# A change to a kernel

A Trainium2 kernel in raw Bass. Each change is traced through the code before it is run; then its result is given, and at the end why.

## The inputs

From the reference program:

~~~python
kernel_name = 'mk_hybrid_d2_jaxref_r4_2a8d07'
~~~

The reference program's inputs, by name, type and shape:

~~~text
L0_attn_a_x: float32 [2, 2048, 256]
L0_attn_a_W_in: float32 [256, 512]
L0_attn_a_W_xproj: float32 [256, 128]
L0_attn_a_W_dt: float32 [64, 256]
L0_attn_a_b_dt: float32 [256]
L0_attn_a_W_out: float32 [256, 256]
L0_attn_a_b_out: float32 [256]
L0_attn_a_W_res: float32 [256, 32]
L0_attn_a_A_log: float32 [16]
L0_attn_b_attn_W: float32 [256, 512]
L0_attn_b_attn_b: float32 [512]
L0_attn_b_freq_W: float32 [512, 64]
L0_attn_b_freq_b: float32 [64]
L0_attn_b_out_W: float32 [128, 256]
L0_attn_b_out_b: float32 [256]
L0_attn_b_proj_W: float32 [256, 256]
L0_attn_b_proj_b: float32 [256]
L0_attn_b_identity: float32 [256]
L0_ffn_slot_init: float32 [64, 256]
L0_ffn_w1: float32 [512, 128]
L0_ffn_b1: float32 [128]
L0_ffn_w2: float32 [128, 64]
L0_ffn_b2: float32 [64]
L0_ffn_tau: float32 [1]
L0_ffn_Wih: float32 [768, 256]
L0_ffn_Whh: float32 [768, 256]
L0_ffn_bih: float32 [768]
L0_ffn_bhh: float32 [768]
L0_ffn_wq: float32 [256, 64]
L0_ffn_bq: float32 [64]
L0_ffn_wk: float32 [256, 64]
L0_ffn_bk: float32 [64]
L0_ffn_wv: float32 [256, 256]
L0_ffn_bv: float32 [256]
L0_ffn_ln_g: float32 [256]
L0_ffn_ln_b: float32 [256]
L0_ffn_wvp: float32 [256, 256]
L0_ffn_bvp: float32 [256]
L0_ffn_wo: float32 [256, 256]
L0_ffn_bo: float32 [256]
L1_attn_a_W_in: float32 [1024, 256]
L1_attn_a_conv_w: float32 [512, 4]
L1_attn_a_conv_b: float32 [512]
L1_attn_a_k_ssm: float32 [512, 1024]
L1_attn_a_D_skip: float32 [512]
L1_attn_a_W_out: float32 [256, 512]
L1_attn_b_Wq: float32 [256, 256]
L1_attn_b_Wk: float32 [256, 256]
L1_attn_b_Wv: float32 [256, 256]
L1_attn_b_Wo: float32 [256, 256]
L1_ffn_W1: float32 [1024, 256]
L1_ffn_b1: float32 [1024]
L1_ffn_W2: float32 [256, 1024]
L1_ffn_b2: float32 [256]
~~~

## The kernel

This version passes the check below. Parts that the changes do not touch are left out, as marked.

~~~python
import numpy as np
from contextlib import ExitStack
import concourse.bass as bass
from concourse import mybir
F32 = mybir.dt.float32
I32 = mybir.dt.int32
ACT = mybir.ActivationFunctionType
ALU = mybir.AluOpType
AX = mybir.AxisListType
P = 128
B, T, D = 2, 2048, 256
NT = B * T // P
# ... lines 13 to 27 left out
    def sb(self, name, shape, dt=F32):
        return self.stack.enter_context(self.nc.sbuf_tensor(f"{self.name}_{name}", shape, dt))
    def ps(self, name, shape):
        return self.stack.enter_context(self.nc.psum_tensor(f"{self.name}_{name}", shape, F32))
    def sem(self, name):
        self.sems.append(self.nc.alloc_semaphore(f"{self.name}_{name}"))
        return self.sems[-1]
# ... lines 35 to 59 left out
def layernorm_phase(nc, env, name, natural=None):
    G, U = 4, 8
    x, xnT = env["x"], env["xnT"]
    with Phase(nc, name) as ph:
# ... lines 64 to 81 left out
        with nc.Block() as block:
            @block.vector
            def _(dve):
# ... lines 85 to 91 left out
                with dve.Fori(0, turns) as i:
                    for s in range(2):
# ... lines 94 to 99 left out
                        for g in range(G):
                            nc.vector.tensor_scalar(xn[:, s, g, :], x[:, bass.ds((i * 2 + s) * G + g, 1), :],
                                                    mvs[:, s, g, 0:1], mvs[:, s, g, 1:2],
                                                    ALU.subtract, ALU.mult).then_inc(xn_done, 1)
# ... lines 104 to 139 left out
N, R = 16, 64
# ... lines 141 to 148 left out
def scan_inputs_phase(nc, env):
# ... lines 150 to 153 left out
    with Phase(nc, "prep") as ph:
# ... lines 155 to 189 left out
        with nc.Block() as block:
# ... lines 191 to 208 left out
            def _(pool):
# ... lines 210 to 212 left out
                for k in range(KD):
                    for c in range(2):
                        for q, src in ((c, w_xp[:, k, R + c:R + 2 * N:2]), (2 + c, w_res[:, k, c:2 * N:2]),
                                       (4 + c, w_xp[:, k, R + 2 * N + c:R + 4 * N:2])):
                            nc.gpsimd.tensor_copy(w_rep[:, k, q, :, :], src.unsqueeze(2).to_broadcast([P, N, E])).then_inc(rep_done, 1)
# ... lines 218 to 342 left out
def scan_phase(nc, env):
# ... lines 344 to 352 left out
    with Phase(nc, "scan") as ph:
# ... lines 354 to 364 left out
        r2, n2, rsq, R, th2, nh, lm, dl, mag, ru, F, cm = (
            ph.sb(n, [P, J]) for n in ("r2", "n2", "rsq", "R", "th2", "nh", "lm", "dl", "mag", "ru", "F", "cm"))
# ... lines 367 to 377 left out
        y_out, left, cleared, taken = ph.sem("y_out"), ph.sem("left"), ph.sem("cleared"), ph.sem("taken")
        counts = [{who: ph.sem(f"{who}_steps{par}") for who in STEPS} for par in range(2)]
        DMAS = B * E
        def after(engine, who, name, par, k):
            if k < 0:
                par, k = 1 - par, CS - 1
            engine.wait_ge(counts[par][who], k * len(STEPS[who][0]) + STEPS[who][0].index(name) + 1)
        def before_step_0(engine, who):
            order, first = STEPS[who]
            engine.sem_inc(counts[1][who], FINAL[who] - (len(order) - order.index(first)))
        def leave(engine, k):
            if k == 1:
                engine.sem_inc(left, 1)
        def following(par, k):
            return (par, k + 1) if k < CS - 1 else (1 - par, 0)
        with nc.Block() as block:
            @block.sync
            def _(sp):
# ... lines 396 to 398 left out
                a_src = ins["L0_attn_a_A_log"].unsqueeze(1).to_broadcast([N, E])
                for b in range(B):
                    sp.dma_start(a_log[b * N * E:(b + 1) * N * E, :], a_src).then_inc(const, 16)
                def load(par, t0):
                    for b in range(B):
                        for e in range(E):
                            src = scratch[b, bass.ds(t0, CS), e * 2 * J:(e + 1) * 2 * J].unsqueeze(0).to_broadcast([N, CS, 2 * J])
# ... lines 406 to 409 left out
                with sp.Fori(0, NCH // CHUNKS) as i:
                    for q in range(CHUNKS):
# ... lines 412 to 415 left out
                        sp.sem_inc(taken, 1)
# ... lines 417 to 426 left out
            def _(pe):
                pe.wait_ge(const, 16 * 5)
                pe.wait_ge(start, 3)
                def carrier(par, slot):
                    for q in range(4):
                        rows = slice(32 * q, 32 * q + 32)
# ... lines 433 to 443 left out
                with pe.Fori(0, NCH // CHUNKS) as i:
                    for q in range(CHUNKS):
# ... lines 446 to 448 left out
                        pe.sem_inc(taken, 1)
# ... lines 450 to 463 left out
            def _(act):
# ... lines 465 to 505 left out
                with act.Fori(0, NCH // CHUNKS) as i:
                    for q in range(CHUNKS):
                        par, n = q % 2, i * CHUNKS + q
                        act.wait_ge(cleared, (n + 1) * CLEARS)
                        act.sem_inc(taken, 1)
# ... lines 511 to 538 left out
            def _(dve):
# ... lines 540 to 548 left out
                def after_state(par, k, slot):
# ... lines 550 to 558 left out
                    stt(sem, dl[:, :], alpha[:, (k + 1) % 2, :], 1.0, lm[:, :], ALU.subtract, ALU.mult)
# ... lines 560 to 565 left out
                    tt(sem, V[:, :, :], hb[:, slot, 0:2, :], F[:, :].unsqueeze(1).to_broadcast([P, 2, J]), ALU.mult)
                def output(par, t0, k):
                    t, cols = k + 1 - YS, slice(4 * (k + 1 - YS), 4 * (k + 1))
# ... lines 569 to 580 left out
                nc.vector.tensor_copy(hb[:, 1, 2, :], h_start[:, 0:1].to_broadcast([P, J])).then_inc(sem, 1)
                dve.wait_ge(h_ready, 1)
                nc.vector.tensor_copy(hb[:, 1, 1, :], h_start[:, 1:2].to_broadcast([P, J])).then_inc(sem, 1)
# ... lines 584 to 587 left out
                with dve.Fori(0, NCH // CHUNKS) as i:
                    for q in range(CHUNKS):
# ... lines 590 to 592 left out
                        dve.sem_inc(taken, 1)
                        for k in range(CS):
# ... lines 595 to 610 left out
                            if k == CS - 1:
                                dve.wait_ge(dma_in[nxt], (i * (CHUNKS // 2) + (q + 1) // 2 + 1) * (DMAS * 16))
                                dve.wait_ge(tab_in, n + 2)
                                dve.sem_inc(taken, 1)
# ... lines 615 to 621 left out
                            for comp in range(2):
                                after(dve, "dve", f"uw{comp}", par, k)
                                stt(sem, hb[:, slot, 2 - comp, :], R[:, :], 0.5, uw[:, comp, :], ALU.subtract, ALU.mult, accum_out=hs[:, comp:comp + 1])
# ... lines 625 to 677 left out
class Chain:
    def __init__(self, sem, names):
        self.sem, self.names = sem, names.split()
    def after(self, engine, name):
        engine.wait_ge(self.sem, self.names.index(name) + 1)
    def before(self, engine, name):
        if self.names.index(name):
            engine.wait_ge(self.sem, self.names.index(name))
# ... lines 686 to 689 left out
def rows(ap, n=P):
    return row(ap).to_broadcast([n, ap.shape[0]])
def k_tiles(ap):
    return ap.rearrange("(k p) e -> p k e", p=P)
def route_phase(nc, env, name):
    ins, xnT, xn, alphaT = env["ins"], env["xnT"], env["xn"], env["alphaT"]
    G = 4
    with Phase(nc, name) as ph:
# ... lines 698 to 714 left out
        total = ph.sb("total", [P, 2, G])
# ... lines 716 to 729 left out
        taken = ph.sem("taken")
        chain = Chain(first, "abs_tau tau mean mean_copied bias bias1")
        turns_a, turns_b = NT // G // 2, TB // G // 2
        with nc.Block() as block:
# ... lines 734 to 754 left out
            def _(pe):
# ... lines 756 to 784 left out
                for b in range(B):
                    nc.tensor.matmul(p_s[b][0:SLOTS, 0:D + 1], zeros[:, 0:SLOTS], zeros[:, :], start=True, stop=False)
                    with pe.Fori(0, turns_b) as i:
                        for s in range(2):
# ... lines 789 to 795 left out
                            pe.sem_inc(taken, 1)
# ... lines 797 to 831 left out
            def _(dve):
# ... lines 833 to 845 left out
                for b in range(B):
                    with dve.Fori(0, turns_b) as i:
                        for s in range(2):
                            n = b * (TB // G) + i * 2 + s
                            dve.wait_ge(lg_done, n + 1)
                            dve.sem_inc(taken, 1)
# ... lines 852 to 859 left out
                            for g in range(G):
                                nc.vector.scalar_tensor_tensor(picked[:, s, g, :], rest[:, s, g, :], 0.5 * NEG, ex[:, s, g, :],
                                                               ALU.is_lt, ALU.mult, accum_out=total[:, s, g:g + 1]).then_inc(picked_done, 1)
                            dve.wait_ge(picked_done, n * G + 3 * G)
                            nc.vector.reciprocal(inv[:, s, :], total[:, s, :]).then_inc(inv_done, 1)
                            dve.wait_ge(inv_done, n + 2)
                            nc.vector.tensor_tensor(alpha[:, s, :, :], picked[:, s, :, :], inv[:, s, :].unsqueeze(2).to_broadcast([P, G, SLOTS]),
# ... lines 867 to 870 left out
def slot_phase(nc, env, name):
# ... lines 872 to 874 left out
    with Phase(nc, name) as ph:
# ... lines 876 to 895 left out
        with nc.Block() as block:
# ... lines 897 to 977 left out
            def _(dve):
# ... lines 979 to 989 left out
                tt("d", t1[:, :], slots[:, :], n_[:, :], ALU.subtract)
# ... lines 991 to 999 left out
                op("yn", lambda: nc.vector.tensor_scalar(yn[:, :], y[:, :], mv[:, 0:1], rstd[:, 0:1], ALU.subtract, ALU.mult))
# ... lines 1001 to 1068 left out
def mix_start_phase(nc, env):
    ins, xnT, parts, mix, mix_bias = env["ins"], env["xnT"], env["parts"], env["mix"], env["mix_bias"]
    with Phase(nc, "mix0") as ph:
# ... lines 1072 to 1085 left out
        q_done, q_copied, f_done, f_copied = ph.sem("q_done"), ph.sem("q_copied"), ph.sem("f_done"), ph.sem("f_copied")
        taken = ph.sem("taken")
        chain = Chain(first, "wide freq wT_p wT prod prod_copied lead bias_p bias_copied")
        DMAS = 4 + 3 * KD + 2 * KD + 2
        with nc.Block() as block:
# ... lines 1091 to 1105 left out
            def _(dve):
                dve.wait_ge(loaded, 16 * DMAS)
                nc.vector.tensor_copy(ob_wide[:, :, :], ob_col[:, :].unsqueeze(2).to_broadcast([P, KD, P])).then_inc(first, 1)
                nc.vector.tensor_tensor(env["freq_bias"][:, :], env["freq_bias"][:, :], half_pi[:, :], ALU.add).then_inc(first, 1)
                chain.before(dve, "bias_p")
                for par in range(2):
                    for b in range(B):
                        nc.vector.tensor_copy(parts[:, par, b, 0:LEAD], lead[:, 0:1].to_broadcast([P, LEAD])).then_inc(filled, 1)
            @block.tensor
            def _(pe):
# ... lines 1116 to 1131 left out
                with pe.Fori(0, NG // 2) as i:
                    for s in range(2):
# ... lines 1134 to 1141 left out
                        pe.wait_ge(f_copied, n + 1)
# ... lines 1143 to 1146 left out
            def _(act):
# ... lines 1148 to 1155 left out
                act.sem_inc(f_copied, 2)
                for b in range(B):
                    with act.Fori(0, NG // B // 2) as i:
                        for s in range(2):
# ... lines 1160 to 1165 left out
                            act.sem_inc(taken, 1)
                            nc.scalar.activation(parts[:, 0, b, bass.ds((i * 2 + s) * GT + LEAD, GT)], p_f[s][:, :], ACT.Copy).then_inc(f_copied, 1)
def mix_levels_phase(nc, env):
# ... lines 1169 to 1171 left out
    with Phase(nc, "mix") as ph:
# ... lines 1173 to 1181 left out
        loaded, taken = ph.sem("loaded"), ph.sem("taken")
# ... lines 1183 to 1186 left out
        with nc.Block() as block:
# ... lines 1188 to 1192 left out
            def _(pe):
                def freqs(level, j, m):
# ... lines 1195 to 1200 left out
                    pe.sem_inc(taken, 1)
# ... lines 1202 to 1214 left out
                with pe.Fori(0, LEVELS) as level:
                    for j in range(NG):
# ... lines 1217 to 1222 left out
                        pe.sem_inc(taken, 1)
# ... lines 1224 to 1227 left out
            def _(act):
# ... lines 1229 to 1242 left out
                with act.Fori(0, LEVELS) as level:
                    for j in range(NG):
# ... lines 1245 to 1253 left out
                        act.sem_inc(taken, 1)
                        nc.scalar.activation(
                            parts[:, :, j // (NG // B), :].rearrange("p r t -> p r t")[:, bass.ds((level + 1) % 2, 1), LEAD + (j % (NG // B)) * GT:LEAD + (j % (NG // B) + 1) * GT],
                            p_t[j % 2][:, :].unsqueeze(1), ACT.Copy).then_inc(parts_done, 1)
            @block.gpsimd
            def _(pool):
                def clamp(j, m):
                    pool.wait_ge(red_done, m * REDUCE + REDUCE)
                    pool.sem_inc(taken, 1)
# ... lines 1263 to 1269 left out
            def _(dve):
                def reduce(j, m):
# ... lines 1272 to 1275 left out
                    nc.vector.tensor_scalar(off[:, s, :], turns[:, s, :], ROUND, -TWO_PI_HI, ALU.subtract, ALU.mult).then_inc(red_done, 1)
# ... lines 1277 to 1391 left out
def ternary_phase(nc, env, name):
    ins, x, xnT = env["ins"], env["x"], env["xnT"]
    GP = GT // P
    with Phase(nc, name) as ph:
# ... lines 1396 to 1400 left out
        hT = ph.sb("hT", [P, FT, GT])
        p_h = [ph.ps(f"p_h{k}", [P, GT]) for k in range(4)]
        p_o = [ph.ps(f"p_o{k}", [P, 512]) for k in range(GP)]
        loaded, first = ph.sem("loaded"), ph.sem("first")
        h_done, relu_done, o_done, added = ph.sem("h_done"), ph.sem("relu_done"), ph.sem("o_done"), ph.sem("added")
        flat = [[w[:, :, :].rearrange("p k f -> p (k f)") for w in ws] for ws in (raw, quant)]
        chain = Chain(first, "abs0 abs1 total scale minus above0 below0 q0 above1 below1 q1")
        with nc.Block() as block:
            @block.sync
            def _(sp):
                sp.dma_start(raw[0][:, :, :], k_tiles(ins["c_W1T"])).then_inc(loaded, 16)
                sp.dma_start(raw[1][:, :, :], k_tiles(ins["c_W2T"])).then_inc(loaded, 16)
                sp.dma_start(b2[:, :], row(ins["L1_ffn_b2"])).then_inc(loaded, 16)
                for k in range(FT):
                    sp.dma_start(b1[:, k:k + 1], column(ins["L1_ffn_b1"][k * P:(k + 1) * P])).then_inc(loaded, 16)
            @block.tensor
            def _(pe):
                chain.before(pe, "total")
                nc.tensor.matmul(p_h[0][:, 0:2], env["ones"][:, :], sums[:, :], start=True, stop=True).then_inc(first, 1)
                chain.after(pe, "q1")
                pe.sem_inc(o_done, 1)
                with pe.Fori(0, NG) as n:
                    for f in range(FT):
                        pe.wait_ge(relu_done, n * FT + f + 1)
                        for k in range(KD):
                            last = nc.tensor.matmul(p_h[f % 4][:, :], quant[0][:, k, f * P:(f + 1) * P], xnT[:, k, bass.ds(n * GT, GT)],
                                                    start=(k == 0), stop=(k == KD - 1))
                        last.then_inc(h_done, 1)
                    for g in range(GP):
                        pe.wait_ge(added, n * GP + g + 1)
                        nc.tensor.matmul(p_o[g][:, 0:D], env["ones"][0:1, :], b2[:, :], start=True, stop=False)
                    for f in range(FT):
                        pe.wait_ge(relu_done, n * FT + f + 5)
                        for g in range(GP):
                            last = nc.tensor.matmul(p_o[g][:, 0:D], hT[:, f, g * P:(g + 1) * P], quant[1][:, f, :],
                                                    start=False, stop=(f == FT - 1))
                            if f == FT - 1:
                                last.then_inc(o_done, 1)
            @block.scalar
            def _(act):
                act.wait_ge(loaded, 16 * (3 + FT))
                for w in range(2):
                    chain.before(act, f"abs{w}")
                    nc.scalar.activation(above[:, :], flat[0][w], ACT.Abs, accum_out=sums[:, w:w + 1]).then_inc(first, 1)
                act.sem_inc(relu_done, 4)
                with act.Fori(0, NG) as n:
                    for f in range(FT):
                        act.wait_ge(h_done, n * FT + f + 1)
                        if f == 0:
                            act.wait_ge(o_done, n * GP + 1)
                        nc.scalar.activation(hT[:, f, :], p_h[f % 4][:, :], ACT.Relu, bias=b1[:, f:f + 1]).then_inc(relu_done, 1)
            @block.vector
            def _(dve):
                def op(name, build):
                    chain.before(dve, name)
                    build().then_inc(first, 1)
                op("scale", lambda: nc.vector.tensor_scalar(scale[:, :], p_h[0][:, 0:2], 0.5 / (D * DFF), 0.5 * EPS_TERNARY, ALU.mult, ALU.add))
                op("minus", lambda: nc.vector.tensor_scalar(minus[:, :], scale[:, :], -1.0, None, ALU.mult))
                for w in range(2):
                    op(f"above{w}", lambda: nc.vector.tensor_scalar(above[:, :], flat[0][w], scale[:, w:w + 1], None, ALU.is_gt))
                    op(f"below{w}", lambda: nc.vector.tensor_scalar(flat[1][w], flat[0][w], minus[:, w:w + 1], None, ALU.is_lt))
                    op(f"q{w}", lambda: nc.vector.tensor_tensor(flat[1][w], above[:, :], flat[1][w], ALU.subtract))
                dve.sem_inc(added, GP)
                with dve.Fori(0, NG) as n:
                    for g in range(GP):
                        dve.wait_ge(o_done, n * GP + g + 2)
                        xs = x[:, bass.ds(n * GP + g, 1), :].rearrange("p o d -> p (o d)")
                        nc.vector.tensor_tensor(xs, xs, p_o[g][:, 0:D], ALU.add).then_inc(added, 1)
def ternary_layer(name):
    def phase(nc, env):
        layernorm_phase(nc, env, name + "_ln")
        ternary_phase(nc, env, name)
    return phase
CH = 2 * D
CT = CH // P
TAPS = 4
KT = 1024
NB = 256
BT = NB // P
BLOCKS = T // NB
# ... lines 1481 to 1487 stand in the diff
        taps = ph.sb("taps", [P, KT // P, CH])
        skip = ph.sb("skip", [1, CH])
        k_spec = ph.sb("k_spec", [P, KB, 2, 2, CH])
        p_k = [ph.ps(f"p_k{q}", [P, CH]) for q in range(8)]
        loaded, skip_added, k_done, k_copied, summed = (ph.sem(n) for n in ("loaded", "skip_added", "k_done", "k_copied", "summed"))
        with nc.Block() as block:
            @block.sync
            def _(sp):
                sp.dma_start(taps[:, :, :], k_tiles(ins["c_kT"])).then_inc(loaded, 16)
                sp.dma_start(skip[:, :], row(ins["L1_attn_a_D_skip"])).then_inc(loaded, 16)
                sp.dma_start(forward[:, :, :, :, :], ins["c_forward"]).then_inc(loaded, 16)
                sp.dma_start(env["inverse"][:, :, :, :], ins["c_inverse"]).then_inc(loaded, 16)
            @block.tensor
            def _(pe):
                pe.wait_ge(skip_added, 1)
                for l in range(KB):
                    for mt in range(2):
                        for c in range(2):
                            q = l * 4 + mt * 2 + c
                            if q >= 8:
                                pe.wait_ge(k_copied, q - 7)
                            for k in range(BT):
                                last = nc.tensor.matmul(p_k[q % 8][:, :], forward[:, k, mt, c, :], taps[:, l * BT + k, :], start=(k == 0), stop=(k == BT - 1))
                            last.then_inc(k_done, 1)
            @block.scalar
            def _(act):
                for l in range(KB):
                    for mt in range(2):
                        for c in range(2):
                            q = l * 4 + mt * 2 + c
                            act.wait_ge(k_done, q + 1)
                            nc.scalar.activation(k_spec[:, l, mt, c, :], p_k[q % 8][:, :], ACT.Copy).then_inc(k_copied, 1)
            @block.vector
            def _(dve):
                dve.wait_ge(loaded, 64)
                nc.vector.tensor_tensor(taps[0:1, 0, :], taps[0:1, 0, :], skip[:, :], ALU.add).then_inc(skip_added, 1)
                for l in range(LAGS):
                    dve.wait_ge(k_copied, 4 * min(l + 1, KB))
                    for mt in range(2):
                        for c in range(2):
                            minus = (mt + c) % 2 == 0
                            dst, shifted = spectra[:, l, mt, c, :], k_spec[:, max(l - 1, 0), mt, 1 - c, :]
                            if l == 0:
                                nc.vector.tensor_copy(dst, k_spec[:, l, mt, c, :]).then_inc(summed, 1)
                            elif l == KB:
                                nc.vector.tensor_scalar(dst, shifted, -1.0 if minus else 1.0, None, ALU.mult).then_inc(summed, 1)
                            else:
                                nc.vector.tensor_tensor(dst, k_spec[:, l, mt, c, :], shifted, ALU.subtract if minus else ALU.add).then_inc(summed, 1)
def convolution_phase(nc, env):
    ins, x, xnT = env["ins"], env["x"], env["xnT"]
    G, forward, inverse = env["filter_spectra"], env["forward"], env["inverse"]
    STEPS = range(-1, BLOCKS + 2)
    HALO = TAPS - 1
    with Phase(nc, "conv") as ph:
        w_in = ph.sb("w_in", [P, KD, 2 * CH])
        w_out = ph.sb("w_out", [P, CT, D])
        conv_w, conv_b = ph.sb("conv_w", [P, CT, TAPS]), ph.sb("conv_b", [P, CT])
        xT = ph.sb("xT", [P, CT, HALO + NB])
# ... lines 1546 to 1552 stand in the diff
        p_z = [ph.ps(f"p_z{k}", [P, 2, NB]) for k in range(2)]
        p_f = [ph.ps(f"p_f{k}", [P, CH]) for k in range(4)]
        loaded = ph.sem("loaded")
# ... lines 1556 to 1569 stand in the diff
        def inside(i):
            return 0 <= i < BLOCKS
        with nc.Block() as block:
            @block.sync
            def _(sp):
                sp.dma_start(w_in[:, :, :], k_tiles(ins["c_conv_W_inT"])).then_inc(loaded, 16)
                sp.dma_start(w_out[:, :, :], k_tiles(ins["c_conv_W_outT"])).then_inc(loaded, 16)
                sp.dma_start(conv_w[:, :, :], k_tiles(ins["L1_attn_a_conv_w"])).then_inc(loaded, 16)
                for k in range(CT):
                    sp.dma_start(conv_b[:, k:k + 1], column(ins["L1_attn_a_conv_b"][k * P:(k + 1) * P])).then_inc(loaded, 16)
            @block.tensor
            def _(pe):
                pe.wait_ge(loaded, 16 * DMAS)
                pe.sem_inc(t_done, 1)
                pe.sem_inc(i_done, 1)
                def project(b, i, first, dst):
                    for ct in range(CT):
                        for k in range(KD):
                            ch = first + ct * P
                            last = nc.tensor.matmul(dst[ct // 2][:, ct % 2, :], w_in[:, k, ch:ch + P], xnT[:, k, bass.ds(b * T + i * NB, NB)],
                                                    start=(k == 0), stop=(k == KD - 1))
                    return last
                with pe.Fori(0, B) as b:
                    for i in STEPS:
                        m = b * BLOCKS + i
                        if inside(i - 2):
                            pe.wait_ge(y_done, m)
                            for t in range(BT):
                                for k in range(CT):
                                    last = nc.tensor.matmul(p_z[0][:, t, :], gate[:, k, t * P:(t + 1) * P], w_out[:, k, :], start=(k == 0), stop=(k == CT - 1))
                            last.then_inc(o_done, 1)
                        if inside(i + 1):
                            pe.wait_ge(y_done, b * BLOCKS + max(i - 1, 0) + 1)
                            pe.wait_ge(x_copied, m + 2)
# ... lines 1604 to 1611 stand in the diff
                                        last = nc.tensor.matmul(p_x[ct // 2][:, ct % 2, :], z_spec[:, mt, c, ct * P:(ct + 1) * P], inverse[:, mt, c, :],
                                                                start=(mt + c == 0), stop=(mt + c == 2))
                            last.then_inc(i_done, 1)
                            pe.wait_ge(added, b * BLOCKS + max(i - 1, 0) + 1)
                            project(b, i - 1, CH, p_z).then_inc(z_done, 1)
                        if inside(i + 1):
                            pe.wait_ge(u_done, m + 2)
                            pe.wait_ge(f_copied, (m + 2) * 4)
                            for ct in range(CT):
                                for t in range(BT):
                                    last = nc.tensor.transpose(p_f[t][:, ct * P:(ct + 1) * P], u[:, ct, t * P:(t + 1) * P], env["ident"][:, :])
                            last.then_inc(t_done, 1)
                            pe.wait_ge(rows_done, m + 2)
                            for mt in range(2):
                                for c in range(2):
                                    for k in range(BT):
                                        last = nc.tensor.matmul(p_f[mt * 2 + c][:, :], forward[:, k, mt, c, :], rows_u[:, k, :], start=(k == 0), stop=(k == BT - 1))
                                    last.then_inc(f_done, 1)
            @block.scalar
            def _(act):
                nc.scalar.preload_act_table_set(SILU)
                act.wait_ge(loaded, 16 * DMAS)
                act.sem_inc(x_copied, 1)
                act.sem_inc(f_copied, 4)
                with act.Fori(0, B) as b:
                    for i in STEPS:
                        m = b * BLOCKS + i
                        if inside(i + 1):
                            slot = (i + 1) % RING
                            act.wait_ge(x_done, m + 2)
                            act.wait_ge(halo_done, m + 2)
                            for h in range(2):
                                last = nc.scalar.activation(xT[:, 2 * h:2 * h + 2, HALO:], p_x[h][:, :, :], ACT.Copy)
                            last.then_inc(x_copied, 1)
                            act.wait_ge(x_copied, m + 3)
                            act.wait_ge(t_done, m + 2)
                            for ct in range(CT):
                                nc.scalar.activation(u[:, ct, :], xT[:, ct, 0:NB], ACT.Identity, scale=conv_w[:, ct, 0:1], bias=conv_b[:, ct:ct + 1]).then_inc(first_done, 1)
                        if inside(i - 1):
                            act.wait_ge(z_done, m)
                            for h in range(2):
                                last = nc.scalar.activation(gate[:, 2 * h:2 * h + 2, :], p_z[h][:, :, :], ACT.Silu)
                            last.then_inc(gate_done, 1)
                        if inside(i + 1):
                            act.wait_ge(filtered, (m + 2) * (CT * HALO))
                            nc.scalar.activation(u[:, :, :], u[:, :, :], ACT.Silu).then_inc(u_done, 1)
                            act.wait_ge(t_done, m + 3)
                            for t in range(BT):
                                last = nc.scalar.activation(rows_u[:, t, :], p_f[t][:, :], ACT.Copy)
                            last.then_inc(rows_done, 1)
# ... lines 1662 to 1697 stand in the diff
                        if inside(i + 1):
                            if i + 1 == 0:
                                pool.wait_ge(x_copied, m + 2)
                                pool.sem_inc(taken, 1)
                                nc.gpsimd.memset(xT[:, :, 0:HALO], 0.0).then_inc(halo_done, 1)
                            else:
# ... lines 1704 to 1722 stand in the diff
                            nc.vector.tensor_tensor(xs, xs, p_z[0][:, :, :], ALU.add).then_inc(added, 1)
                        if inside(i + 1):
                            for j in range(1, TAPS):
                                for ct in range(CT):
                                    if j == 1:
                                        dve.wait_ge(first_done, (m + 1) * CT + ct + 1)
                                    else:
                                        dve.wait_ge(filtered, (m + 1) * (CT * HALO) + (j - 2) * CT + ct + 1)
# ... lines 1731 to 1737 stand in the diff
                            for h in range(2):
                                last = nc.vector.tensor_tensor(gate[:, 2 * h:2 * h + 2, :], p_x[h][:, :, :], gate[:, 2 * h:2 * h + 2, :], ALU.mult)
                            last.then_inc(y_done, 1)
def convolution_layer(nc, env):
    layernorm_phase(nc, env, "ln_c")
    with Phase(nc, "convolution") as ph:
        env["filter_spectra"] = ph.sb("filter_spectra", [P, LAGS, 2, 2, CH])
        env["forward"] = ph.sb("forward", [P, BT, 2, 2, P])
        env["inverse"] = ph.sb("inverse", [P, 2, 2, NB])
        long_filter_phase(nc, env)
        convolution_phase(nc, env)
HEADS, HD = 16, 16
THETA = 10000.0
PARTS = 3
HG = 4
GROUPS = B * HEADS // HG
TERMS = [(0, 0), (0, 1), (0, 2), (1, 0), (1, 1), (2, 0)]
ROWS = len(TERMS) * HD
VW = 32
BF16 = mybir.dt.bfloat16
def attention_inputs_phase(nc, env):
    ins, xnT, v, scratch = env["ins"], env["xnT"], env["v"], env["qk_scratch"]
    GP = GT // P
    UNITS = 4
    with Phase(nc, "qkv") as ph:
        names = ["c_WqT", "c_WqT_pair", "c_WkT", "c_WkT_pair", "c_WvT"]
        w = [ph.sb(f"w{n}", [P, KD, D]) for n in range(len(names))]
        cos, sin = ph.sb("cos", [P, T]), ph.sb("sin", [P, T])
        xt = ph.sb("xt", [P, 2, KD, P])
        t1, t2, rot, rest = (ph.sb(n, [P, 2, GT]) for n in ("t1", "t2", "rot", "rest"))
        parts = ph.stack.enter_context(nc.sbuf_tensor("qkv_parts", [P, 2, PARTS, GT], BF16))
        p_w = [[ph.ps(f"p_w{s}{k}", [P, GT]) for k in range(2)] for s in range(2)]
        p_v = [ph.ps(f"p_v{s}", [P, GT]) for s in range(2)]
        loaded, w_done, t_done, rot_done, part_done, rest_done = (
            ph.sem(n) for n in ("loaded", "w_done", "t_done", "rot_done", "part_done", "rest_done"))
        stored = [ph.sem(f"stored{s}") for s in range(2)]
        last_done, xt_done, v_done, v_copied, taken = (ph.sem(n) for n in ("last_done", "xt_done", "v_done", "v_copied", "taken"))
        GB = NG // B
        with nc.Block() as block:
            @block.sync
            def _(sp):
                for n, name in enumerate(names):
                    sp.dma_start(w[n][:, :, :], k_tiles(ins[name])).then_inc(loaded, 16)
                sp.dma_start(cos[:, :], ins["c_cos"]).then_inc(loaded, 16)
                sp.dma_start(sin[:, :], ins["c_sin"]).then_inc(loaded, 16)
                for s in range(2):
                    sp.sem_inc(stored[s], 16)
                for b in range(B):
                    with sp.Fori(0, GB) as i:
                        for u in range(UNITS):
                            m = (b * GB + i) * UNITS + u
                            sp.wait_ge(last_done, m + 1)
                            dst = scratch[u // 2, b, :, u % 2 * P:(u % 2 + 1) * P, bass.ds(i * GT, GT)].rearrange("r p t -> p r t")
                            sp.dma_start(dst, parts[:, u % 2, :, :]).then_inc(stored[u % 2], 16)
                for s in range(2):
                    sp.wait_ge(stored[s], NG * (UNITS // 2) * 16 + 16)
            @block.gpsimd
            def _(pool):
                pool.sem_inc(rest_done, 2)
                with pool.Fori(0, NG) as g:
                    for u in range(UNITS):
                        m, s = g * UNITS + u, u % 2
                        pool.wait_ge(v_done, m + 1)
                        pool.sem_inc(taken, 1)
                        nc.gpsimd.tensor_copy(xt[:, s, :, :], xnT[:, :, bass.ds(m * P, P)]).then_inc(xt_done, 1)
                        pool.wait_ge(part_done, m * 2 + 1)
                        nc.gpsimd.tensor_tensor(rest[:, s, :], rot[:, s, :], parts[:, s, 0, :], ALU.subtract).then_inc(rest_done, 1)
                        pool.wait_ge(part_done, m * 2 + 2)
                        nc.gpsimd.tensor_tensor(parts[:, s, 2, :], rest[:, s, :], parts[:, s, 1, :], ALU.subtract).then_inc(last_done, 1)
            @block.tensor
            def _(pe):
                pe.wait_ge(loaded, 16 * (len(names) + 2))
                pe.sem_inc(v_done, 2)
                with pe.Fori(0, NG) as g:
                    for u in range(UNITS):
                        m, s = g * UNITS + u, u % 2
                        pe.wait_ge(t_done, (m + 1) * 2)
                        for sw in range(2):
                            for k in range(KD):
                                last = nc.tensor.matmul(p_w[s][sw][:, :], w[u // 2 * 2 + sw][:, k, u % 2 * P:(u % 2 + 1) * P], xnT[:, k, bass.ds(g * GT, GT)],
# ... lines 1818 to 1839 left out
            def _(act):
                act.sem_inc(v_copied, 2)
                with act.Fori(0, NG) as g:
                    for u in range(UNITS):
# ... lines 1844 to 1848 left out
                        act.sem_inc(taken, 1)
# ... lines 1850 to 1852 left out
def attention_phase(nc, env):
# ... lines 1854 to 1882 left out
    with Phase(nc, "attn") as ph:
# ... lines 1884 to 1908 left out
        with nc.Block() as block:
            @block.sync
            def _(sp):
                def load(it, h):
                    s, b, first = it % 2, it // (GROUPS // B), (it % (GROUPS // B) * HG + h) * HD
                    for w, dst in enumerate((qT[s], kT[s])):
                        for n, term in enumerate(TERMS):
                            src = scratch[w, b:b + 1, term[w], first:first + HD, :].rearrange("o d t -> d o t")
# ... lines 1917 to 2069 left out
            def _(dve):
# ... lines 2071 to 2090 left out
                def top_split(m):
# ... lines 2092 to 2096 left out
                    nc.vector.scalar_tensor_tensor(top_rest[:, :], top[:, :], -1.0, top_parts[:, 0, :], ALU.mult, ALU.subtract).then_inc(top_done, 1)
# ... lines 2098 to 2100 left out
                    nc.vector.tensor_tensor(top_parts[:, 2, :], top_rest[:, :], top_parts[:, 1, :], ALU.subtract).then_inc(top_done, 1)
# ... lines 2102 to 2105 left out
                def divide(chunk):
# ... lines 2107 to 2113 left out
                    nc.vector.tensor_tensor(dst, turned[:, :, :, 0:HD], inv[:, :, :].unsqueeze(3).to_broadcast([P, GP, HG, HD]), ALU.mult).then_inc(divided, 1)
# ... lines 2115 to 2257 left out
~~~

## The check

Each version is built for the chip and then run in the instruction-level simulator with its race detector on. The run must end, and the outputs must be finite and agree with the reference within bounds. A version can fail by a data race, a semaphore race, a deadlock, NaN or inf, wrong values, a read of memory that it has not written, or a refusal by the build. The simulator fills memory that was never written with NaN and refuses most reads of bytes that still belong to an earlier tile.

## Change 1, to the kernel above

~~~diff
--- before.py
+++ after.py
@@ -1481,7 +1481,6 @@
 KB = KT // NB
 LAGS = KB + 1
 RING = LAGS
-DV = 320
 def long_filter_phase(nc, env):
     ins, spectra, forward = env["ins"], env["filter_spectra"], env["forward"]
     with Phase(nc, "filter") as ph:
@@ -1546,7 +1545,7 @@
         u = ph.sb("u", [P, CT, NB])
         rows_u = ph.sb("rows_u", [P, BT, CH])
         spec = ph.sb("spec", [P, RING, 2, 2, CH])
-        by_re, by_im, t_re, t_im = (ph.sb(n, [P, 2, CH]) for n in ("by_re", "by_im", "t_re", "t_im"))
+        total, term = (ph.sb(n, [P, 2, 2, CH]) for n in ("total", "term"))
         z_spec = ph.sb("z_spec", [P, 2, 2, CH])
         gate = ph.sb("gate", [P, CT, NB])
         p_x = [ph.ps(f"p_x{k}", [P, 2, NB]) for k in range(2)]
@@ -1556,14 +1555,14 @@
         x_done, x_copied, halo_done, first_done, filtered, u_done = (
             ph.sem(n) for n in ("x_done", "x_copied", "halo_done", "first_done", "filtered", "u_done"))
         t_done, rows_done, f_done, f_copied = (ph.sem(n) for n in ("t_done", "rows_done", "f_done", "f_copied"))
-        pw_v, pw_p = ph.sem("multiplied_vector"), ph.sem("multiplied_gpsimd")
+        multiplied = ph.sem("multiplied")
         z_done, gate_done, i_done, y_done, o_done, added = (ph.sem(n) for n in ("z_done", "gate_done", "i_done", "y_done", "o_done", "added"))
         taken = ph.sem("taken")
         DMAS = 3 + CT
         def lags(i):
             return min(i + 1, LAGS)
         def ops(i):
-            return 4 * lags(i)
+            return 2 * lags(i) + 1
         BATCH_OPS = sum(2 * ops(i) for i in range(BLOCKS))
         def ops_before(i, mt):
             return sum(2 * ops(j) for j in range(i)) + mt * ops(i)
@@ -1604,8 +1603,7 @@
                             project(b, i + 1, 0, p_x).then_inc(x_done, 1)
                         if inside(i - 1):
                             pe.wait_ge(x_copied, b * BLOCKS + min(i + 2, BLOCKS) + 1)
-                            pe.wait_ge(pw_v, b * BATCH_OPS + ops_before(i, 0) + 1)
-                            pe.wait_ge(pw_p, b * BATCH_OPS + ops_before(i, 0) + 1)
+                            pe.wait_ge(multiplied, b * BATCH_OPS + ops_before(i, 0) + 1)
                             for ct in range(CT):
                                 for mt in range(2):
                                     for c in range(2):
@@ -1662,36 +1660,10 @@
                             for q in range(4):
                                 act.wait_ge(f_done, (m + 1) * 4 + q + 1)
                                 if i + 1 >= RING and q % 2 == 0:
-                                    act.wait_ge(pw_v, b * BATCH_OPS + ops_before(i, q // 2 + 1) + 1)
-                                    act.wait_ge(pw_p, b * BATCH_OPS + ops_before(i, q // 2 + 1) + 1)
+                                    act.wait_ge(multiplied, b * BATCH_OPS + ops_before(i, q // 2 + 1) + 1)
                                 nc.scalar.activation(spec[:, slot, q // 2, q % 2, :], p_f[q][:, :], ACT.Copy).then_inc(f_copied, 1)
-            def multiply(engine, sem, b, i, mt, chans):
-                m, n = b * BLOCKS + i, chans.stop - chans.start
-                base = b * BATCH_OPS + ops_before(i, mt) + 1
-                engine.wait_ge(f_copied, (m + 1) * 4 + 2 * mt + 2)
-                for l in range(lags(i)):
-                    if l != 1:
-                        engine.wait_ge(sem, base + max(4 * l - 2, 0))
-                    source = spec[:, (i - l) % RING, mt, :, chans]
-                    re = G[:, l, mt, 0, chans].unsqueeze(1).to_broadcast([P, 2, n])
-                    im = G[:, l, mt, 1, chans].unsqueeze(1).to_broadcast([P, 2, n])
-                    if l == 0:
-                        engine.tensor_tensor(by_re[:, :, chans], source, re, ALU.mult).then_inc(sem, 1)
-                        engine.tensor_tensor(by_im[:, :, chans], source, im, ALU.mult).then_inc(sem, 1)
-                        continue
-                    engine.tensor_tensor(t_re[:, :, chans], source, re, ALU.mult).then_inc(sem, 1)
-                    engine.tensor_tensor(t_im[:, :, chans], source, im, ALU.mult).then_inc(sem, 1)
-                    engine.wait_ge(sem, base + 4 * l - 1)
-                    engine.tensor_tensor(by_re[:, :, chans], by_re[:, :, chans], t_re[:, :, chans], ALU.add).then_inc(sem, 1)
-                    engine.wait_ge(sem, base + 4 * l)
-                    engine.tensor_tensor(by_im[:, :, chans], by_im[:, :, chans], t_im[:, :, chans], ALU.add).then_inc(sem, 1)
-                engine.wait_ge(sem, base + 4 * lags(i) - 2)
-                engine.wait_ge(i_done, m + 1)
-                engine.tensor_tensor(z_spec[:, mt, 0, chans], by_re[:, 0, chans], by_im[:, 1, chans], ALU.subtract).then_inc(sem, 1)
-                engine.tensor_tensor(z_spec[:, mt, 1, chans], by_re[:, 1, chans], by_im[:, 0, chans], ALU.add).then_inc(sem, 1)
             @block.gpsimd
             def _(pool):
-                pool.sem_inc(pw_p, 1)
                 with pool.Fori(0, B) as b:
                     for i in STEPS:
                         m = b * BLOCKS + i
@@ -1704,19 +1676,31 @@
                                 pool.wait_ge(filtered, (m + 1) * (CT * HALO))
                                 pool.sem_inc(taken, 1)
                                 nc.gpsimd.tensor_copy(xT[:, :, 0:HALO], xT[:, :, NB:NB + HALO]).then_inc(halo_done, 1)
-                        if inside(i):
-                            for mt in range(2):
-                                multiply(nc.gpsimd, pw_p, b, i, mt, slice(DV, CH))
             @block.vector
             def _(dve):
-                dve.sem_inc(pw_v, 1)
+                dve.sem_inc(multiplied, 1)
                 dve.sem_inc(y_done, 1)
                 dve.sem_inc(added, 1)
+                def multiply(b, i, mt):
+                    m, base = b * BLOCKS + i, b * BATCH_OPS + ops_before(i, mt) + 1
+                    dve.wait_ge(f_copied, (m + 1) * 4 + 2 * mt + 2)
+                    for l in range(lags(i)):
+                        source = spec[:, (i - l) % RING, mt, :, :].unsqueeze(1).to_broadcast([P, 2, 2, CH])
+                        factor = G[:, l, mt, :, :].unsqueeze(2).to_broadcast([P, 2, 2, CH])
+                        dve.wait_ge(multiplied, base + max(2 * l - 1, 0))
+                        nc.vector.tensor_tensor((term if l else total)[:, :, :, :], source, factor, ALU.mult).then_inc(multiplied, 1)
+                        if l:
+                            dve.wait_ge(multiplied, base + 2 * l)
+                            nc.vector.tensor_tensor(total[:, :, :, :], total[:, :, :, :], term[:, :, :, :], ALU.add).then_inc(multiplied, 1)
+                    dve.wait_ge(multiplied, base + 2 * lags(i) - 1)
+                    dve.wait_ge(i_done, m + 1)
+                    nc.vector.tensor_tensor(z_spec[:, mt, 0, :], total[:, 0, 0, :], total[:, 1, 1, :], ALU.subtract).then_inc(multiplied, 1)
+                    nc.vector.tensor_tensor(z_spec[:, mt, 1, :], total[:, 0, 1, :], total[:, 1, 0, :], ALU.add).then_inc(multiplied, 1)
                 with dve.Fori(0, B) as b:
                     for i in STEPS:
                         m = b * BLOCKS + i
                         if inside(i):
-                            multiply(nc.vector, pw_v, b, i, 0, slice(0, DV))
+                            multiply(b, i, 0)
                         if inside(i - 2):
                             dve.wait_ge(o_done, m - 1)
                             xs = x[:, bass.ds(b * TB + (i - 2) * BT, BT), :]
@@ -1731,7 +1715,7 @@
                                     nc.vector.scalar_tensor_tensor(u[:, ct, :], xT[:, ct, j:j + NB], conv_w[:, ct, j:j + 1], u[:, ct, :],
                                                                    ALU.mult, ALU.add).then_inc(filtered, 1)
                         if inside(i):
-                            multiply(nc.vector, pw_v, b, i, 1, slice(0, DV))
+                            multiply(b, i, 1)
                         if inside(i - 1):
                             dve.wait_ge(i_done, m + 1)
                             dve.wait_ge(gate_done, m)
~~~

### Trace

1. The diff, hunk by hunk.
   - `DV = 320`, the channel split point, is removed.
   - Four buffers `by_re, by_im, t_re, t_im` of `[P, 2, CH]` become two buffers `total, term` of `[P, 2, 2, CH]`.
   - Semaphores `pw_v`, `pw_p` become `multiplied`; `ops(i)` goes from `4 * lags(i)` to `2 * lags(i) + 1`.
   - PE's two waits before the inverse transform become one on `multiplied`.
   - ACT's two waits before reusing a `spec` slot become one. The shared `multiply` and Pool's initial increment go.
   - Pool's `multiply(..., slice(DV, CH))` at `inside(i)` goes; a DVE-only `multiply` over all of CH is added.
   - The second DVE call (mt = 1) is changed likewise.

2. Space and shapes. CH = 512 fp32. Old: 4 × 2 × 512 × 4 = 16384 B per partition. New: 2 × 4 × 512 × 4 = 16384 B. There is no growth. `source` is `[P, 2, CH]` unsqueezed at 1, `factor` unsqueezed at 2, both broadcast to `[P, 2, 2, CH]`, which is a partition dim and three free dims. The Trainium skill describes the two-tensor Vector layout as three 3-D patterns and takes the partitions from dim 0 separately, so three free dims fit. All operands are fp32 in SBUF from partition 0, so the two inputs start in one quadrant.

3. Arithmetic. `total[:, a, c]` accumulates spec_c × G_a. The real part is `total[:, 0, 0] - total[:, 1, 1]`, that is re·re − im·im. The imaginary part is `total[:, 0, 1] + total[:, 1, 0]`, that is im·re + re·im. This matches the removed formulas `by_re[0] - by_im[1]` and `by_re[1] + by_im[0]`.

4. Counts. Lag 0 gives one increment, each further lag two, the z pair two: 1 + 2(lags − 1) + 2 = 2·lags + 1, as `ops` says. With BLOCKS = 8 and LAGS = 5, lags run 1, 2, 3, 4, 5, 5, 5, 5, and ops run 3, 5, 7, 9, 11, 11, 11, 11, sum 68, so BATCH_OPS = 136. The initial `dve.sem_inc(multiplied, 1)` explains the +1 in `base`.

5. DVE self-ordering. The skill says the DVE drain does not make a same-engine read after write safe, so each wait matters.
   - l = 0 waits `base`: every earlier op is complete, so `total` may be overwritten after the previous z reads.
   - l = 1 waits base + 1 (lag 0 written), writes `term`, reaching base + 2. The add waits base + 2 and reaches base + 3.
   - l = 2 waits base + 3, so `term` is free. l = 4 waits base + 7, and its add waits base + 8 and reaches base + 9.
   - The z pair waits base + 2·5 − 1 = base + 9. For lags = 1 it waits base + 1. Both are exact.

6. PE. At loop index i it needs z_spec of block i − 1. `ops_before(i, 0) + 1` counts all blocks below i; for i = 8 it is 136 + 1, both z writes of block 7 included. In the other direction, z writes wait `i_done >= m + 1`, unchanged. All increments of `multiplied` come from DVE, a strict FIFO, so one source meets each wait. This closes.

7. ACT and the `spec` ring. Block i + 1 ≥ 5 overwrites the slot of block i − 4, last read by `multiply(b, i, mt)` at lag 4. The wait `ops_before(i, q // 2 + 1) + 1` covers it. At the next batch, no wait stands for block 0. ACT at i = 8 waits `z_done >= m`, and PE reached `project` only after `multiplied` covered block 7. That order holds without Pool.

8. DVE versus PE deadlock. At index i DVE's mt = 0 product needs f_copied of block i, made at index i − 1, and its z write needs i_done of block i − 2, which PE issues at index i − 1. PE's stage needs products of blocks below i. No cycle appears.

9. Pool, with its product block removed. The removed block carried `engine.wait_ge(f_copied, (m + 1) * 4 + 2 * mt + 2)`. Did any Pool instruction rely on it? Pool now holds only the halo work.
   - For block ≥ 1: `pool.wait_ge(filtered, (m + 1) * (CT * HALO))` before the copy, which covers all filter reads of the previous block.
   - For block 0 of a batch: `pool.wait_ge(x_copied, m + 2)` and then `memset(xT[:, :, 0:HALO], 0.0)`.

10. Block 0, b = 0: m = −1, the wait is x_copied ≥ 1, met by ACT's initial increment. Nothing earlier reads xT.

11. Block 0, b = 1: m = 7, the wait is x_copied ≥ 9. ACT's increments are 1 initially and one per block. The eighth copy (block 7, index i = 6, m = 6) brings it to 9. Readers of block 7's halo come after that copy:
   - ACT: `activation(u[:, ct, :], xT[:, ct, 0:NB], ...)`, issued after `act.wait_ge(x_copied, m + 3)`, i.e. 9, and `t_done`.
   - DVE: `scalar_tensor_tensor(u..., xT[:, ct, j:j + NB], ...)` for j = 1, 2, twelve ops with j = 3, waiting on `first_done` and `filtered`. Columns 1 and 2 are halo columns.

12. What does Pool do between? Its last halo copy in b = 0 is at i = 6 for block 7, waiting filtered ≥ 84, block 6's filter. Indices 7, 8 and 9 are now empty for Pool. Then b = 1, i = −1 waits x_copied ≥ 9 only. In the earlier version, Pool's product of block 7 at i = 7 waited f_copied ≥ (7 + 1) × 4 + 2 = 34. f_copied follows f_done, rows_done, t_done, u_done and finally `act.wait_ge(filtered, (m + 2) * (CT * HALO))` = 96. That chain ordered the memset after block 7's filter, and it is gone.

13. Could something else order it? `pool.sem_inc(taken, 1)` is an increment, not a wait. The loops are per engine, and other phases have engines without any loop (ternary's `sp`), so a back edge cannot be a common barrier; thresholds carry `b` and are never reset. Back in b = 0, Pool's filtered ≥ 84 concerns block 6. Nothing remains between the memset and block 7's reads. ACT's first reads and the DVE filter of block 7 are unordered with the Pool write of `xT[:, :, 0:3]`. On a timeline, Pool wakes on the very increment that lets ACT proceed, while twelve DVE ops are still to come, so zeros can also replace the true halo.

14. Weighing. Arithmetic, counts, space and the remaining waits hold. The fault is the memset at the start of batch 1 against the filter reads of block 7, present on every schedule as an unordered pair. The wrong numbers would be a consequence visible only later, at the comparison. The race detector should report the memset on xT against ACT's or DVE's reads first: a data race.

Verdict before the run: it fails with a data race (chance of passing: 8 in 100).

### Result

The version failed with a data race.

~~~text
RaceCondition: Single-core race (core 0)
WRITE(conv_xT) without proper synchronization with prior op READ(conv_xT) which is Activation instruction #39118, but this WRITE is only synchronized with Activation instructions through #39117.
Prior Instruction I-31286 : ACT Activation wait:S[conv_t_done]>=R[Activation_tmp_31236] out=[dt.float32@conv_u_set:[[1024, 128], [1, 256]]] in=[dt.float32@conv_xT_set:[[1036, 128], [1, 256]], dt.float32@conv_conv_b_set:[[4, 128], [1, 1]], dt.float32@conv_conv_w_set:[[16, 128], [1, 1]], 0] func=ActivationFunctionType.Identity  update:S[conv_first_done]++1
Current Instruction I-31345 :  PL Memset out=[dt.float32@conv_xT_set:[[1036, 128], [259, 4], [1, 3]]] mode=Const constant=0  update:S[conv_halo_done]++1
~~~

## Trying a fix

Steps 11 to 13 found it: the Pool memset I-31345 overwrites `xT` halo columns that ACT's Identity read I-31286 (#39118) still needs, being ordered only through #39117. Pool must wait until block 7's twelve `filtered` increments, which follow ACT's reads, have arrived.

~~~diff
--- before.py
+++ after.py
@@ -1670,5 +1670,5 @@
                         if inside(i + 1):
                             if i + 1 == 0:
-                                pool.wait_ge(x_copied, m + 2)
+                                pool.wait_ge(filtered, (m + 1) * (CT * HALO))
                                 pool.sem_inc(taken, 1)
                                 nc.gpsimd.memset(xT[:, :, 0:HALO], 0.0).then_inc(halo_done, 1)
~~~

For b = 1 the wait becomes 96, the last filter step of block 7; each first filter step waits on `first_done`, so ACT's reads are covered too. For b = 0 it is 0 and passes. DVE reaches 96 at i = 6 without batch 1's memset, so no cycle arises. The `spec` ring stays ordered through `z_done`. The remaining risk is a second fault in batch 1 that the stop hid, which looks small. Chance of passing: 93 in 100.

The patched version passed the check.

The pass confirms that waiting on `filtered` orders batch 1's memset after block 7's reads, and shows no second fault; no chip ran it. It cures the fault. "Pool must wait until block 7's twelve" overstates: `xT[:, ct, j:j + NB]` at j = 3 starts past the halo, so eight increments, a count of 92, cover the halo readers. The patch gives up the memset's overlap with j = 3. The other halo branch already waits so.

## Why change 1 failed

The deciding rule is in the message: a write must be synchronized with the prior read. Before the change, Pool's own f_copied wait for block 7's product, 34, stood behind that block's filter and kept the memset back.

A chip is exposed too: the Trainium skill's architecture page makes the engines independent except for semaphores, so zeros can replace halo columns still to be read. Not run.

The trace in hindsight. The forecast was right. Steps 11 to 13 decided it. The message confirms the ACT side; the DVE side is not named.

Step 8 is false in "its z write needs i_done of block i − 2, which PE issues at index i − 1". With the initial increment, i_done ≥ m + 1 means m inverses, so block i − 1, which PE issues at index i. No cycle follows: that inverse needs products only of blocks below i, and the copy of block i + 1 that PE also waits for needs DVE only up to index i − 1.

Step 2 infers from the layout's name that three free dims fit. The failing version reached the simulator, so the build accepted them. The pass of the patched version settles the doubts on arithmetic, counts and the `spec` ring as far as the simulator goes.

To carry over. When a block of work moves off an engine, list the waits that leave with it. For each later read or write on that engine, check that a remaining wait, direct or through a chain, still orders it after the earlier accesses that it conflicts with. Here that is a once-per-batch memset after the last readers of the previous batch.
